# A change to a kernel

A Trainium2 kernel in raw Bass. Each change is traced through the code before it is run; then its result is given, and at the end why.

## The inputs

From the reference program:

~~~python
kernel_name = 'mk_perceiver_d2_seqx_r2_9d626f'
~~~

The reference program's inputs, by name, type and shape:

~~~text
x: float32 [8, 64, 512]
ctx_1024: float32 [8, 1601, 512]
mask_BxS2_bk0: bool [8, 1601]
L0_xattn_wq: float32 [512, 512]
L0_xattn_bq: float32 [512]
L0_xattn_wk: float32 [512, 512]
L0_xattn_bk: float32 [512]
L0_xattn_wv: float32 [512, 512]
L0_xattn_bv: float32 [512]
L0_xattn_wo: float32 [512, 512]
L0_xattn_bo: float32 [512]
L0_attn_Wq: float32 [16, 32, 32]
L0_attn_Wp: float32 [512, 512]
L0_attn_bp: float32 [512]
L0_ffn_gate_w: float32 [64, 512]
L0_ffn_gate_bias: float32 [64]
L0_ffn_Wg: float32 [64, 352, 512]
L0_ffn_Wu: float32 [64, 352, 512]
L0_ffn_Wd: float32 [64, 512, 352]
L0_ffn_Sg: float32 [704, 512]
L0_ffn_Su: float32 [704, 512]
L0_ffn_Sd: float32 [512, 704]
L1_xattn_Wq: float32 [512, 512]
L1_xattn_bq: float32 [512]
L1_xattn_Wkv: float32 [512, 1024]
L1_xattn_bkv: float32 [1024]
L1_xattn_Wo: float32 [512, 512]
L1_xattn_bo: float32 [512]
L1_attn_Wq: float32 [512, 512]
L1_attn_Wk: float32 [512, 512]
L1_attn_Wv: float32 [512, 512]
L1_attn_Wo: float32 [512, 512]
L1_attn_bo: float32 [512]
L1_ffn_rhs: float32 [512, 512]
~~~

## The kernel

This version passes the check below. Parts that the changes do not touch are left out, as marked.

~~~python
from contextlib import ExitStack
import numpy as np
import concourse.bass as bass
from concourse import mybir
F32 = mybir.dt.float32
F32R = mybir.dt.float32r
BF16 = mybir.dt.bfloat16
I32 = mybir.dt.int32
U32 = mybir.dt.uint32
U8 = mybir.dt.uint8
ALU = mybir.AluOpType
ACT = mybir.ActivationFunctionType
AX = mybir.AxisListType
RMAX = bass.bass_isa.ReduceOp.max
P = 128
B, S1, D, S2 = 8, 64, 512, 1601
T = B * S1
# ... lines 18 to 21 left out
E, I, TOPK, NG, TG = 64, 352, 8, 8, 4
# ... lines 23 to 39 left out
def perceiver(nc, a, out):
    acc = [nc.dram_tensor(f"moe_acc{i}", (T + P, D), F32, kind="Internal").ap() for i in range(2)]
    xrow = nc.dram_tensor("moe_rows", (T + P, D), F32, kind="Internal").ap()
    with ExitStack() as ctx:
# ... lines 44 to 49 left out
        with nc.sbuf_tensor("qbd", [P, NC, B, P], F32) as qbd:
# ... lines 51 to 53 left out
        causal = sb("causal", [P, S1])
# ... lines 55 to 71 left out
        with nc.sbuf_tensor("R0", [P, 13400], F32) as R0:
            pass
        R0_r = sb("R0_r", [P, 13400], F32R)
        S_N = 14200 + NT * D + 4 * NC * D
        with nc.sbuf_tensor("S", [P, S_N], F32) as S:
            pass
        S_r = sb("S_r", [P, S_N], F32R)
        R1 = S[:, 0:14200]
        slot_at = lambda i: 14200 + NT * D + i * NC * D
        square = lambda v, at, n: v[:, at:at + n * D].rearrange("p (t d) -> p t d", d=D)
        xn = square(S, 14200, NT)
        slot = [square(S, slot_at(i), NC) for i in range(4)]
        PS = ctx.enter_context(nc.psum_tensor("PS", [P, 8, 512], F32))
# ... lines 85 to 99 left out
        s64 = [m.view(NP, 2, S1) for _ in range(2)]
# ... lines 101 to 111 left out
        idle = Arena(flat(xnT[:, :, :]))
        wdn = [m.view(3, D), idle.view(3, D)] + [m.view(3, D) for _ in range(2)]
        m.view(NC, P)
        xg = [xn[:, k, :] for k in range(NBUF)]
        yrow = [x[:, k, :] for k in range(NBUF)]
        act_g = m.view(I)
        hid = m.view(I)
        hT = m.view(3, P)
        sgate = [m.view(I) for _ in range(2)]
        shid = [m.view(I) for _ in range(2)]
        shT = hT
        assert m.at <= 13400, m.at
        hi_at, lo_at = (10240, m.at - 4 * I), (m.at - 4 * I + NC * P, m.at - 4 * I + 2 * NC * P)
        xgT_hi = [Arena(R0_r, at).view(NC, P) for at in hi_at]
        xgT_lo = [Arena(R0_r, at).view(NC, P) for at in lo_at]
        assert lo_at[1] + NC * P <= 13400
        m = Arena(R1)
        iota128 = m.view(P)
        upper = m.view(P)
        ones = m.view(P)
        zero512 = m.view(D)
        scores = m.view(NT, E)
        choice = m.view(NT, E)
        tmp64 = m.view(NT, E)
        srt = m.view(NT, NG, 8)
        gsum = m.view(NT, NG)
        gtop = m.view(NT, 8)
        gidx = m.view(NT, 8).bitcast(U32)
        gidxf = m.view(NT, 8)
        eqg = m.view(NT, NG, TG)
        gmask = m.view(NT * NG)
        top8 = m.view(NT, 8)
        idx8 = m.view(NT, 8).bitcast(U32)
        idx8f = m.view(NT * 8)
        eq = m.view(NT, 8, E)
        sel = m.view(NT, E)
        slotm = m.view(NT, E)
        wsum = m.view(NT)
        wnorm = m.view(NT)
        wk = m.view(NT * 8)
        slk = m.view(NT * 8)
        sdiv = m.view(NT * 8)
        smod = m.view(NT * 8)
        tokv = m.view(NT * 8)
        cnt = m.view(E)
        ntile = m.view(E)
        cum = m.view(E)
        base = m.view(E)
        cmp64 = m.view(E)
        assert m.at <= H_EVEN, m.at
        m = Arena(R1, H_ODD)
        eqt = m.view(NT, 8, E)
        eqB = m.view(8, NCOL)
        assert m.at <= WGU1_AT, m.at
        oneA = [Arena(R1, H_ODD + i * 8 * P).view(8, P) for i in range(2)]
        twoB = [Arena(R1, 896 + i * 16 * NCOL).view(8, 2, NCOL) for i in range(2)]
        iotap = sb("iotap", [P, 1])
        pad_row = sb("pad_row", [P, 1])
        tok_id = sb("tok_id", [P, NT])
        idx_tab = sb("idx_tab", [P, NCOL], I32)
        w_tab = sb("w_tab", [P, NCOL])
        gcol = sb("gcol", [P, NBUF], I32)
        scol = sb("scol", [P, NBUF], I32)
        eot = sb("eot", [P, 2])
        eot_row = sb("eot_row", [1, P], I32)
        n_iter = sb("n_iter", [1, 1], I32)
        m = Arena(R0)
        vx = [m.view(KT_N, D // 2) for _ in range(2)]
        x_odd = Arena(R0, m.at).view(NT, D)
        sx = [m.view(S2) for _ in range(4)]
        assert m.at <= 13400, m.at
        def chunks(region, at):
            return [region[:, at + NC * k0:at + NC * (k0 + w)].rearrange("p (c k) -> p c k", c=NC)
                    for (k0, _), w in zip(KC, KW)]
        SP = KT_N * P
        ctx_raw, ctx_lo, ctx_hi = chunks(R1, 0), chunks(S_r, 0), chunks(S_r, NC * SP)
        assert WGU1_AT >= NC * (SP + KC[3][0]) and WGU1_AT + NC * 2 * I <= 14200
        qraw, qzero = (R1[:, 2 * NC * SP + i * P:2 * NC * SP + (i + 1) * P] for i in range(2))
        kh = [[sb(f"kh{i}{half}", [P, KN[3]], F32R) for half in "hl"] for i in range(2)]
        qb = [[sb(f"qb{i}{half}", [P, P], F32R) for half in "hl"] for i in range(2)]
# ... lines 192 to 198 stand in the diff
        spread = sb("spread", [P, P])
        zsum = sb("zsum", [P, S1])
        nmx = sb("nmx", [P, 2])
        rsx = sb("rsx", [P, 2])
        rix = sb("rix", [P, 2])
        m = Arena(R0)
        rhs = m.view(NC, D)
        rabs = m.view(D)
        rscale = m.view(D)
        lscale = m.view(NT)
        linv = m.view(NT)
        rtmp = m.view(NC, D)
        rq = m.view(NC, D // 2).bitcast(BF16)
        lq = m.view(NC, T // 2).bitcast(BF16)
        ld_x = sem("ld_x"); ld_l0kv = [sem(f"ld_l0kv{c}") for c in range(NC)]; ld_vb0 = sem("ld_vb0"); ld_bo0 = sem("ld_bo0"); ld_l0v = sem("ld_l0v"); ld_l0q = sem("ld_l0q"); ld_l0o = sem("ld_l0o")
        ld_bias = sem("ld_bias"); ld_small = sem("ld_small"); ld_p = sem("ld_p"); ld_boa = sem("ld_boa")
        ld_gate = sem("ld_gate"); ld_sh = sem("ld_sh"); ld_l1q = sem("ld_l1q"); ld_l1o = sem("ld_l1o")
        ld_l1a = sem("ld_l1a"); ld_l1ao = sem("ld_l1ao"); ld_bo1 = sem("ld_bo1"); ld_boa1 = sem("ld_boa1")
        ld_rhs = sem("ld_rhs"); ld_wkv = sem("ld_wkv"); ld_vb1 = sem("ld_vb1")
        consts = sem("consts"); pool_seq = sem("pool_seq"); dve_seq = sem("dve_seq")
        mv_ready = sem("mv_ready"); rstd_ready = sem("rstd_ready"); xn_ready = sem("xn_ready"); xt_made = sem("xt_made"); xT_ready = sem("xT_ready")
        xb_ready = sem("xb_ready"); q_made = sem("q_made"); q_ready = sem("q_ready")
        k_made = sem("k_made"); k_ready = sem("k_ready"); v_made = sem("v_made"); v_ready = sem("v_ready")
        sc_made = sem("sc_made"); sm_ready = sem("sm_ready"); p_ready = sem("p_ready"); pn_ready = sem("pn_ready")
        pt_made = sem("pt_made"); pt_act = sem("pt_act"); pv_made = sem("pv_made")
        zt_ready = sem("zt_ready")
        pj_made = sem("pj_made"); x_ready = sem("x_ready")
        wbd_ready = sem("wbd_ready"); zpad_set = sem("zpad_set"); rix_ready = sem("rix_ready"); dve_x = sem("dve_x")
        dve_seq3 = sem("dve_seq3"); dve_seq4 = sem("dve_seq4"); pool_seq4 = sem("pool_seq4")
        ff_x = sem("ff_x"); ff_y = sem("ff_y")
        lg_made = sem("lg_made"); lg_exp = sem("lg_exp"); sel_ready = sem("sel_ready"); rank_made = sem("rank_made")
        ab_ready = sem("ab_ready"); tab_made = sem("tab_made"); eot_ready = sem("eot_ready")
        eot_made = sem("eot_made"); tables = sem("tables"); n_ready = sem("n_ready"); rows_out = sem("rows_out"); acc_out = sem("acc_out")
        sh_g = sem("sh_g"); sh_u = sem("sh_u"); sh_silu = sem("sh_silu"); sh_h = sem("sh_h")
        sh_t = sem("sh_t"); sh_ht = sem("sh_ht"); sh_d = sem("sh_d"); sh_y = sem("sh_y")
        w_gu = [sem(f"w_gu{k}") for k in range(NBUF)]; w_dn = [sem(f"w_dn{k}") for k in range(NBUF)]; g_made = sem("g_made"); u_made = sem("u_made")
        silu_ready = sem("silu_ready"); h_ready = sem("h_ready"); ht_made = sem("ht_made")
        ht_ready = sem("ht_ready"); xg_loaded = [sem(f"xg_loaded{k}") for k in range(NBUF)]; xg_made = sem("xg_made")
        xg_ready = sem("xg_ready"); xl_ready = sem("xl_ready"); wh_ready = sem("wh_ready"); wl_ready = sem("wl_ready"); y_made = sem("y_made"); y_ready = sem("y_ready"); y_added = [sem(f"y_added{i}") for i in range(2)]
        gcol_set = sem("gcol_set"); scol_set = sem("scol_set"); acc_in = sem("acc_in")
        ctx_ld = [sem(f"ctx_ld{c}") for c in range(4)]
        mask_ld = sem("mask_ld"); mask_set = sem("mask_set"); mask_part = sem("mask_part")
        w_hi = sem("w_hi"); w_lo = sem("w_lo"); hi_ready = sem("hi_ready"); lo_ready = sem("lo_ready"); lo0_ready = sem("lo0_ready")
        pads_set = sem("pads_set"); kx_made = sem("kx_made"); kh_ready = sem("kh_ready"); kl_ready = sem("kl_ready"); vx_made = sem("vx_made"); vx_ready = sem("vx_ready")
        q_taken = sem("q_taken"); qh_set = sem("qh_set"); ql_ready = sem("ql_ready"); sx_made = sem("sx_made"); sx_read = sem("sx_read"); sx_max = sem("sx_max")
        px_ready = sem("px_ready"); ptx_made = sem("ptx_made"); ptx_act = sem("ptx_act"); ptx_dve = sem("ptx_dve")
        pvx_made = sem("pvx_made"); rx_made = sem("rx_made"); spread_set = sem("spread_set"); zs_ready = sem("zs_ready"); seq_c = sem("seq_c"); zx_ready = sem("zx_ready")
        xx_ready = sem("xx_ready")
        rq_ready = sem("rq_ready"); lq_made = sem("lq_made"); lq_ready = sem("lq_ready")
        ff_made = sem("ff_made"); rabs_ready = sem("rabs_ready"); rmax_ready = sem("rmax_ready"); out_done = sem("out_done")
        pj1_made = sem("pj1_made")
        class Chain:
            def __init__(self, eng, s):
                self.eng, self.s, self.n = eng, s, 0
            def __call__(self, ins):
                ins.then_inc(self.s, 1)
                self.n += 1
                self.eng.wait_ge(self.s, self.n)
        def count(eng, value):
            return value if isinstance(value, int) else eng.snap(eng.to_reg(value))
        MV = [0, NT, 2 * NT, 3 * NT, 3 * NT + 1, 4 * NT + 1]
        tile = lambda t: slice(t * P, (t + 1) * P)
        def ln_stats(link, t):
            link(nc.vector.bn_stats(st[:, t, :], x[:, t, :]))
            link(nc.vector.bn_aggr(mv[:, t, :], st[:, t, :]))
            nc.vector.tensor_scalar(rstd[:, t:t + 1], mv[:, t, 1:2], EPS, None, ALU.add).then_inc(mv_ready, 1)
        def ln_scale(dve, n, t):
            dve.wait_ge(rstd_ready, MV[n] + t + 1)
            nc.vector.tensor_scalar(xn[:, t, :], x[:, t, :], mv[:, t, 0:1], rstd[:, t:t + 1],
                                    ALU.subtract, ALU.mult).then_inc(xn_ready, 1)
        def ln_pow(pool, n, t):
            pool.wait_ge(mv_ready, MV[n] + t + 1)
            nc.gpsimd.tensor_tensor(rstd[:, t:t + 1], rstd[:, t:t + 1], neg_half[:, t:t + 1],
                                    ALU.pow).then_inc(rstd_ready, 1)
        def out_bias(pool, n, t):
            pool.wait_ge(xn_ready, NT * n + t + 1)
            nc.gpsimd.tensor_tensor(x[:, t, :], x[:, t, :], bias_r[:, :], ALU.add).then_inc(xb_ready, 1)
        def ln_dve(dve, link, n):
            for t in range(NT):
                last = nc.vector.bn_stats(st[:, t, :], x[:, t, :])
# ... lines 279 to 302 left out
        def turned_copy(eng, copy, n, t, bank):
            eng.wait_ge(xt_made, NT * n + t + 1)
            copy(xnT[:, :, tile(t)], PS[:, bank, :].rearrange("p (c k) -> p c k", c=NC)).then_inc(xT_ready, 1)
        def xt_copy(eng, copy, n, tiles):
            for t in tiles:
                turned_copy(eng, copy, n, t, t)
        def q_pe(pe, w, n, L, bank=4):
# ... lines 310 to 315 left out
        def q_dve(dve, L, bias, bank=4):
            for dc in range(NC):
                dve.wait_ge(q_made, NC * L + dc + 1)
                src = PS[:, bank + dc, :].rearrange("p (b q) -> p b q", b=B)
                for h in range(2):
                    last = nc.vector.tensor_scalar(qbd[:, dc, :, h * S1:(h + 1) * S1], src, bias_c[:, bias, dc:dc + 1],
# ... lines 322 to 331 left out
        def heads_apart(src, t):
            src = src.rearrange("p c (b q) -> p c b q", b=2)
            for h in range(2):
                last = nc.vector.tensor_scalar(qbd[:, :, 2 * t:2 * t + 2, h * S1:(h + 1) * S1], src,
                                               halfmask[:, h:h + 1], None, ALU.mult)
            return last
        def scores_of(pe, k, t):
            if k:
                pe.wait_ge(sm_ready, k)
            for par in range(2):
                b = 2 * t + par
                for m in (0, 4, 1, 5, 2, 6, 3, 7):
                    r, dc = 64 * (m // 4), m % 4
                    c0 = (2 * dc + par) * S1
                    last = nc.tensor.matmul(PS[:, SC_B + m // 4, c0:c0 + S1],
                                            qbd[r:r + 64, dc, b, :], kT[r:r + 64, dc, b * S1:(b + 1) * S1],
# ... lines 348 to 359 left out
        def p_times_v(pe, k, t):
            pe.wait_ge(pt_act, k + 1)
            for g in range(4):
                for par in range(2):
                    r = slice(64 * par, 64 * par + 64)
                    for dc in range(NC):
                        v0 = (4 * dc + g) * HD
                        last = nc.tensor.matmul(PS[HD * dc:HD * dc + HD, ZT_B + par, g * S1:(g + 1) * S1],
                                                v64[r, t, v0:v0 + HD],
                                                pT64[k % 2][r, 4 * (g // 2) + dc, S1 * (g % 2):S1 * (g % 2) + S1],
# ... lines 370 to 383 left out
        def pt_copy(act, k):
# ... lines 385 to 387 left out
            nc.scalar.copy(pT64[k % 2].rearrange("p (a b) c -> p a (b c)", a=2),
                           PS[:, PT_B:PT_B + 2, :]).then_inc(pt_act, 1)
        def zt_copy(act, k, t):
            act.wait_ge(pv_made, k + 1)
            nc.scalar.copy(xnT[:, :, tile(t)].rearrange("p g (a q) -> p a g q", a=2),
                           PS[:, ZT_B:ZT_B + 2, 0:NC * S1].rearrange("p a (g q) -> p a g q", g=NC)).then_inc(zt_ready, 1)
        def shifted(dve, link, k, masked):
# ... lines 395 to 397 left out
            src = PS[:, SC_B:SC_B + 2, :].rearrange("p a (r b k) -> p (a r) b k", b=2, k=S1)
            sv, mx = s64[k % 2], smx[:, k % 2, :].rearrange("p (a b) -> p a b", a=NP)
            if masked:
                link(nc.vector.tensor_tensor(sv, src, causal[:, :].unsqueeze(1).unsqueeze(1)
                                             .to_broadcast([P, NP, 2, S1]), ALU.add))
                src = sv
            link(nc.vector.tensor_reduce(mx, src, AX.X, ALU.max))
            nc.vector.tensor_tensor(sv, src, mx.unsqueeze(3).to_broadcast([P, NP, 2, S1]),
                                    ALU.subtract).then_inc(sm_ready, 1)
        def normed(dve, link, k):
# ... lines 408 to 411 left out
            nc.vector.tensor_tensor(sv, sv, rinv[:, :].rearrange("p (a b) -> p a b", a=NP).unsqueeze(3)
                                    .to_broadcast([P, NP, 2, S1]), ALU.mult).then_inc(pn_ready, 1)
# ... lines 414 to 454 left out
        def first_pool(pool):
# ... lines 456 to 461 left out
            for h in range(2):
                r = slice(64 * h, 64 * h + 64)
                link(nc.gpsimd.affine_select(out=causal[r, :], in_=causal[r, :], compare_op=ALU.is_ge, fill=NEG,
                                             base=0, pattern=[[-1, S1]], channel_multiplier=1))
# ... lines 466 to 701 left out
        def shared_ht(act, k):
# ... lines 703 to 705 left out
            nc.scalar.copy(shT[:, 0:2, :], PS[:, 6, 0:2 * P].rearrange("p (a b) -> p a b", a=2))
            nc.scalar.copy(shT[0:96, 2, :], PS[0:96, 6, 2 * P:3 * P]).then_inc(sh_ht, 1)
        def first_act(act):
# ... lines 709 to 713 left out
            def rows_c(n, t):
                turned_copy(act, nc.scalar.copy, n, t, T_B)
            def keys_c(t):
                act.wait_ge(q_made, NT + t + 1)
                nc.scalar.copy(kT[:, :, tile(t)], PS[:, Q_B, :].rearrange("p (c k) -> p c k", c=NC)
                               ).then_inc(k_ready, 1)
            def values_c(t):
                act.wait_ge(v_made, NT + t + 1)
                nc.scalar.copy(v64[:, t, :], PS[:, T_B, :]).then_inc(v_ready, 1)
# ... lines 723 to 780 left out
            for k in range(1, 6):
                shared_silu(k)
                shared_ht(act, k - 1)
                if k == 2:
                    act.wait_ge(ld_wkv, 32)
                    for i in range(2):
                        nc.scalar.copy(wkv_hi[i], slot[1 + 2 * i][:, :, :]).then_inc(w_hi, 1)
# ... lines 788 to 793 left out
        def first_dve(dve):
# ... lines 795 to 803 left out
            def queries_b(L, t):
                if L == 0:
                    dve.wait_ge(q_made, t + 1)
                    dve.wait_ge(ld_bias, 16)
                    for dc in range(NC):
                        src = PS[:, Q_B, dc * P:(dc + 1) * P].rearrange("p (b q) -> p b q", b=2)
                        for h in range(2):
                            last = nc.vector.tensor_scalar(qbd[:, dc, 2 * t:2 * t + 2, h * S1:(h + 1) * S1], src,
# ... lines 812 to 1029 left out
        KTS = [[kt for kt in range(KT_N) if kt // 4 == tg] for tg in range(4)]
# ... lines 1031 to 1081 left out
                pool.wait_ge(q_taken, 4 * b + dc + 1)
                nc.gpsimd.tensor_tensor(hi[:, :], qraw[:, :], qzero[:, :], ALU.add).then_inc(qh_set, 1)
                pool.wait_ge(qh_set, 4 * b + dc + 1)
                nc.gpsimd.tensor_tensor(lo[:, :], qraw[:, :], hi[:, :].bitcast(F32),
                                        ALU.subtract).then_inc(ql_ready, 1)
                pool.wait_ge(ql_ready, 4 * b + dc + 1)
            pool.wait_ge(pads_set, 3)
            pool.wait_ge(q_ready, 3 * NC)
            take_q(0, 0, 0)
            take_q(0, 1, 0)
            pool.wait_ge(ld_bo1, 16)
            add_out_bias(pool, 3)
            for dc in (2, 3):
                pool.wait_ge(sx_made, 8 * (dc - 1))
                take_q(0, dc, 0)
            for b in range(1, B):
                pool.wait_ge(q_ready, 3 * NC)
                pool.wait_ge(sx_made, 32 * b - 8)
                take_q(b, 0, b)
                for c in range(4):
                    ctx_rest(b, c)
                for dc in (1, 2, 3):
                    pool.wait_ge(sx_made, 32 * b + 8 * (dc - 1))
                    take_q(b, dc, b)
        def xattn_pe(pe):
            def group(b, dc, w):
                kind, i = w
                at, bank, made = group_of(b, dc, w), bank_of(b, dc, w), plan(b, dc)
                need = chunk_of(w)
                if dc == 3 and need > max([-1] + [chunk_of(v) for v in made[:made.index(w)]]):
                    if made is not PRE_MADE:
                        pe.wait_ge(lo_ready, 2 + 4 * b + need + 1)
                    elif need < 2:
                        pe.wait_ge(lo_ready, need + 1)
                    else:
                        pe.wait_ge(lo0_ready, need - 1)
                if not (made is PRE_MADE and made.index(w) < 2):
                    dc2, (kind2, i2) = (dc, made[made.index(w) - 2]) if made is PRE_MADE else GROUPS[at - 2]
                    b2 = b if at >= 2 else b - 1
                    if kind2 == "k":
                        pe.wait_ge(kl_ready, 4 * key_half(b2, dc2) + i2 + 1)
                    else:
                        pe.wait_ge(vx_ready, KT_N * value_unit(b2, dc2) + i2 + 1)
                if kind == "k":
                    n = KN[i]
                    f0 = (dc + 1) % 4 * P
                    for cc in range(NC):
                        for w3, x3 in ((wkv_hi, ctx_hi), (wkv_lo, ctx_hi), (wkv_hi, ctx_lo)):
                            last = nc.tensor.matmul(PS[:, bank, 0:n], w3[0][:, cc, f0:f0 + P],
                                                    x3[i][:, cc, 0:n],
                                                    start=(cc == 0 and w3 is wkv_hi and x3 is ctx_hi),
                                                    stop=(cc == NC - 1 and x3 is ctx_lo))
                    last.then_inc(kx_made, 1)
                else:
                    f0, k0 = (0 if dc == 3 else 256), i * P - KC[need][0]
                    for cc in range(NC):
                        for w3, x3 in ((wkv_hi, ctx_hi), (wkv_hi, ctx_lo), (wkv_lo, ctx_hi)):
                            last = nc.tensor.matmul(PS[:, bank, 0:256], x3[need][:, cc, k0:k0 + P],
                                                    w3[1][:, cc, f0:f0 + 256],
                                                    start=(cc == 0 and w3 is wkv_hi and x3 is ctx_hi),
                                                    stop=(cc == NC - 1 and w3 is wkv_lo))
                    last.then_inc(vx_made, 1)
            def score(b, dc, c):
                h, n = key_half(b, dc), KN[c]
                if c == 0:
                    pe.wait_ge(ql_ready, h + 1)
                pe.wait_ge(kl_ready, 4 * h + c + 1)
                if not (isinstance(b, int) and b < 0 and c == 0):
                    pe.wait_ge(sx_read, 8 * h + 2 * c)
                (qh, ql), (kh_, kl_) = qb[(dc + 1) % 2], kh[c % 2]
                for q3, k3 in ((qh, kh_), (qh, kl_), (ql, kh_)):
                    for p in range(2):
                        r = 64 * p
                        last = nc.tensor.matmul(PS[:, p, 0:n], q3[r:r + 64, :], k3[r:r + 64, 0:n],
                                                start=(q3 is qh and k3 is kh_), stop=(q3 is ql))
                        if q3 is ql:
                            last.then_inc(sx_made, 1)
            def token(b, dc, w):
                if w[0] == "s":
                    score(b, dc, w[1])
# ... lines 1162 to 1169 stand in the diff
                                               sx[2 * (dc % 2) + p][:, kt * P:kt * P + n], ident[:, :])
                last.then_inc(ptx_made, 1)
            def pv(b, dc, tg):
                u, hf = 4 * b + dc, dc // 2
                pe.wait_ge(ptx_act, 4 * u + tg + 1)
                pe.wait_ge(ptx_dve, 4 * u + tg + 1)
                if tg == 0:
                    pe.wait_ge(zx_ready, u + 1)
                    if dc % 2 == 0:
                        pe.wait_ge(vx_ready, KT_N * (2 * b + hf + 1))
                for i, kt in enumerate(KTS[tg]):
                    n = rows(kt)
# ... lines 1182 to 1188 stand in the diff
            def sums(b, dc):
                pe.wait_ge(spread_set, 4 * b + dc + 1)
                nc.tensor.matmul(PS[:, 5, 0:S1], spread[:, :], same_q[:, :], start=True, stop=True).then_inc(rx_made, 1)
            def project(t):
                if t == 0:
                    pe.wait_ge(vx_ready, KT_N * 2 * B)
                    pe.wait_ge(kl_ready, 4 * 4 * B)
                    pe.wait_ge(ld_l1o, 128)
                pe.wait_ge(zx_ready, min(8 * t + 9, 4 * B))
                if t >= 2:
                    pe.wait_ge(xx_ready, t - 1)
                for jh in range(4):
                    last = nc.tensor.matmul(PS[:, 6 + t % 2, :], xnT[:, jh, t * P:(t + 1) * P],
                                            slot[2][:, jh, :], start=(jh == 0), stop=(jh == 3))
                last.then_inc(pj1_made, 1)
            def unit(b, dc, more=True):
                share = SLOTS[dc] if more else [[]] * 5
# ... lines 1206 to 1213 stand in the diff
                        sums(b, dc)
                    for w in share[tg + 1]:
# ... lines 1216 to 1221 stand in the diff
                token(-1, 3, w)
            xt_pe(pe, 3)
            pe.wait_ge(ld_l1q, 16)
            q_pe(pe, wq1, 3, 2, bank=0)
            pe.wait_ge(pads_set, 3)
            for w in PRE[1]:
                token(-1, 3, w)
            for b in range(B - 1):
                for dc in range(4):
                    unit(b, dc)
            for dc in range(3):
                unit(B - 1, dc)
            unit(B - 1, 3, more=False)
            pe.wait_ge(zx_ready, 4 * B + 1)
            project(NT - 1)
        def ctx_high(b, c):
            nc.scalar.wait_ge(ctx_ld[c], 16 * (b + 1))
            n = KC[c][1]
            nc.scalar.copy(ctx_hi[c][:, :, 0:n], ctx_raw[c][:, :, 0:n]).then_inc(hi_ready, 1)
        def xattn_act(act):
            def key_high(b, dc, c):
                h, n = key_half(b, dc), KN[c]
                act.wait_ge(kx_made, 4 * h + c + 1)
                f = (dc + 1) % 4
                nc.scalar.activation(kh[c % 2][0][:, 0:n], PS[:, bank_of(b, dc, ("k", c)), 0:n], ACT.Identity,
                                     bias=bias_c[:, 3, f:f + 1]).then_inc(kh_ready, 1)
            def token(b, dc, w):
                if w[0] == "k":
                    key_high(b, dc, w[1])
            def ex(h, dc, p):
                act.wait_ge(sx_max, 2 * h + p + 1)
                v = sx[2 * (dc % 2) + p][:, 0:S2]
                nc.scalar.activation(v, v, ACT.Exp, scale=SC, bias=nmx[:, p:p + 1],
                                     accum_out=rsx[:, p:p + 1]).then_inc(px_ready, 1)
            def unit(b, dc, more=True):
                u = 4 * b + dc
                share = SLOTS[dc] if more else [[]] * 5
                fetch = dc == 2 and b < B - 1
                for w in share[0]:
                    token(b, dc, w)
# ... lines 1262 to 1268 stand in the diff
                    for w in share[tg + 1]:
                        token(b, dc, w)
                    if fetch and tg in (0, 1):
                        ctx_high(b + 1, tg + 1)
                if more:
                    for p in range(2):
                        ex(u + 1, dc + 1, p)
            ctx_high(0, 2)
            ctx_high(0, 3)
            for w in PRE[0]:
                token(-1, 3, w)
            xt_copy(act, nc.scalar.copy, 3, (0, 2))
            for w in PRE[1]:
                token(-1, 3, w)
            for p in range(2):
                ex(0, 0, p)
            for b in range(B - 1):
                for dc in range(4):
                    unit(b, dc)
            for dc in range(3):
                unit(B - 1, dc)
            unit(B - 1, 3, more=False)
        def xattn_dve(dve):
            link = Chain(dve, dve_seq3)
            seq = dve_x
            def v_out(b, dc, i):
                n, hf = rows(i), 0 if dc == 3 else 1
                dve.wait_ge(vx_made, KT_N * value_unit(b, dc) + i + 1)
                nc.vector.tensor_tensor(vx[hf][0:n, i, :], PS[0:n, bank_of(b, dc, ("v", i)), 0:256],
                                        vbias[0:n, hf * 256:hf * 256 + 256], ALU.add).then_inc(vx_ready, 1)
            def key_low(b, dc, c):
                n, f = KN[c], (dc + 1) % 4
                hi, lo = kh[c % 2]
                dve.wait_ge(kh_ready, 4 * key_half(b, dc) + c + 1)
                nc.vector.scalar_tensor_tensor(out=lo[:, 0:n], in0=PS[:, bank_of(b, dc, ("k", c)), 0:n],
                                               scalar=bias_c[:, 3, f:f + 1], in1=hi[:, 0:n].bitcast(F32),
                                               op0=ALU.add, op1=ALU.subtract).then_inc(kl_ready, 1)
            def masked(b, dc, c):
                h, (k0, n) = key_half(b, dc), KC[c]
                for p in range(2):
                    made = count(dve, 8 * h + 2 * c + p + 1)
                    dve.wait_ge(ld_vb1, 16)
                    dve.wait_ge(sx_made, made)
                    nc.vector.tensor_tensor_reduce(out=sx[2 * ((dc + 1) % 2) + p][:, k0:k0 + n], in0=PS[:, p, 0:n],
                                                   in1=maskadd[:, k0:k0 + n], scale=1.0, scalar=-3e38, op0=ALU.add,
                                                   op1=ALU.max, accum_out=mx4[:, p, c:c + 1]).then_inc(sx_read, 1)
                if c == 3:
                    for p in range(2):
                        dve.wait_ge(sx_read, 8 * h + 7 + p)
                        nc.vector.tensor_reduce(nmx[:, p:p + 1], mx4[:, p, :], AX.X, ALU.max).then_inc(seq, 1)
                        dve.wait_ge(seq, 2 * h + p + 1)
                        nc.vector.tensor_scalar(nmx[:, p:p + 1], nmx[:, p:p + 1], -SC, None,
                                                ALU.mult).then_inc(sx_max, 1)
            def token(b, dc, w):
                {"k": key_low, "v": v_out, "s": masked}[w[0]](b, dc, w[1])
            def set_mask(b, c):
                k0, n = KC[c]
                dve.wait_ge(mask_ld, 16 * (b + 1))
                done, value = (mask_set, b + 1) if c == 3 else (mask_part, 3 * b + c + 1)
                nc.vector.tensor_scalar(maskadd[:, k0:k0 + n], mask8[:, k0:k0 + n], NEG, None,
                                        ALU.mult).then_inc(done, 1)
                dve.wait_ge(done, value)
            def project_out(t):
                dve.wait_ge(xb_ready, 2 * NT + 1)
                dve.wait_ge(pj1_made, t + 1)
                nc.vector.tensor_tensor(x[:, t, :], x[:, t, :], PS[:, 6 + t % 2, :], ALU.add).then_inc(xx_ready, 1)
            def unit(b, dc, more=True):
                u = 4 * b + dc
                share = SLOTS[dc] if more else [[]] * 5
                for w in share[0]:
                    token(b, dc, w)
                dve.wait_ge(px_ready, 2 * u + 2)
                nc.vector.reciprocal(rix[:, :], rsx[:, :]).then_inc(rix_ready, 1)
                dve.wait_ge(rix_ready, u + 1)
                nc.vector.tensor_tensor(spread[:, :].rearrange("p (a m) -> p a m", a=2),
                                        own_head[:, :, :, :].rearrange("p a h d -> p a (h d)"),
                                        rix[:, :].unsqueeze(2).to_broadcast([P, 2, 2 * HD]),
                                        ALU.mult).then_inc(spread_set, 1)
# ... lines 1347 to 1353 stand in the diff
                    for w in share[tg + 1]:
                        token(b, dc, w)
                    if not more and tg < 3:
                        project_out(tg)
                dve.wait_ge(rx_made, u + 1)
                dve.wait_ge(pvx_made, u + 1)
                nc.vector.tensor_copy(zsum[:, :], PS[:, 5, 0:S1]).then_inc(zs_ready, 1)
                dve.wait_ge(zs_ready, u + 1)
                nc.vector.tensor_tensor(xnT[:, dc, tokens(b)], PS[:, 4, 0:S1], zsum[:, :], ALU.mult).then_inc(zx_ready, 1)
            def tokens(b):
                return slice(S1 * b, S1 * b + S1) if isinstance(b, int) else bass.ds(S1 * b, S1)
            nc.vector.memset(own_head[:, :, :, :], 0.0).then_inc(seq_c, 1)
            dve.wait_ge(seq_c, 1)
            for h in range(2):
                nc.vector.memset(own_head[S1 * h:S1 * h + S1, :, h, :], 1.0)
            nc.vector.tensor_tensor(same_q[:, :], ident[:, 0:S1], ident[:, S1:P], ALU.add).then_inc(zx_ready, 1)
            for c in (2, 3):
                n = KC[c][1]
                dve.wait_ge(hi_ready, c + 1)
                nc.vector.tensor_tensor(ctx_lo[c][:, :, 0:n], ctx_raw[c][:, :, 0:n],
                                        ctx_hi[c][:, :, 0:n].bitcast(F32), ALU.subtract).then_inc(lo0_ready, 1)
            for c in range(4):
                set_mask(0, c)
            dve.wait_ge(ld_vb1, 16)
            for w in PRE[0]:
                token(-1, 3, w)
            dve.wait_ge(acc_in, 32)
            for t in range(NT):
                last = nc.vector.tensor_tensor(x[:, t, :], x[:, t, :], x_odd[:, t, :], ALU.add)
            link(last)
            ln_dve(dve, link, 3)
            xt_copy(dve, nc.vector.tensor_copy, 3, (1, 3))
            q_dve(dve, 2, 2, bank=0)
            for w in PRE[1]:
                token(-1, 3, w)
            for b in range(B - 1):
                for dc in range(4):
                    unit(b, dc)
            for dc in range(3):
                unit(B - 1, dc)
            unit(B - 1, 3, more=False)
            project_out(NT - 1)
            dve.wait_ge(xx_ready, NT)
        def last_sync(sp):
            sp.wait_ge(pvx_made, 4 * B)
            sp.dma_start(rhs, a["l1_rhs"]).then_inc(ld_rhs, 16)
            for t in range(NT):
                sp.wait_ge(ff_x, t + 1)
                sp.dma_start(out[t * P:(t + 1) * P, :], x[:, t, :]).then_inc(out_done, 16)
            sp.wait_ge(out_done, 16 * NT)
        def last_pool(pool):
            ln_pow(pool, 4, 0)
            ln_pow(pool, 4, 1)
            ln_pow(pool, 4, 2)
            ln_pow(pool, 4, 3)
            pool.wait_ge(ld_boa1, 16)
            out_bias(pool, 4, 0)
            out_bias(pool, 4, 1)
            pool.wait_ge(rabs_ready, 1)
            nc.gpsimd.partition_all_reduce(rscale, rabs, P, RMAX).then_inc(rmax_ready, 1)
            out_bias(pool, 4, 2)
            out_bias(pool, 4, 3)
            for t in range(NT):
                ln_pow(pool, 5, t)
        def last_pe(pe):
            def rows_t(t):
                if t:
                    pe.wait_ge(xT_ready, 4 * NT + t)
                    pe.wait_ge(k_ready, 2 * NT + t)
                else:
                    pe.wait_ge(xx_ready, NT)
                rows_turned(pe, 4, t, T_B)
            def queries(t):
                pe.wait_ge(xT_ready, 4 * NT + t + 1)
                pe.wait_ge(q_ready, 3 * NT + t)
                pe.wait_ge(ld_l1a, 48)
                features_of_tile(slot[3], t, Q_B).then_inc(q_made, 1)
            def keys(t):
                pe.wait_ge(xT_ready, 4 * NT + t + 1)
                pe.wait_ge(ld_l1a, 48)
# ... lines 1434 to 1513 left out
        def last_act(act):
            def rows_c(t):
                turned_copy(act, nc.scalar.copy, 4, t, T_B)
            def keys_c(t):
                act.wait_ge(k_made, NT + t + 1)
                nc.scalar.copy(kT[:, :, tile(t)], PS[:, T_B, :].rearrange("p (c k) -> p c k", c=NC)
                               ).then_inc(k_ready, 1)
            def values_c(t):
                act.wait_ge(v_made, 2 * NT + t + 1)
                nc.scalar.copy(v64[:, t, :], PS[:, O_B, :]).then_inc(v_ready, 1)
# ... lines 1524 to 1529 left out
            def ints_c(t):
                act.wait_ge(xt_made, 5 * NT + t + 1)
                nc.scalar.copy(lq[:, :, tile(t)], PS[:, T_B, :].rearrange("p (c k) -> p c k", c=NC)
# ... lines 1533 to 1644 left out
        def weights_high(r, k):
# ... lines 1646 to 1649 left out
            for h in range(2):
                c = slice(GU_HALF * h, GU_HALF * h + GU_HALF)
                nc.scalar.copy(wgu_hi[k % 2][:, c, :, :], wgu[k][:, c, :, :]).then_inc(wh_ready, 1)
# ... lines 1653 to 1659 left out
        with nc.Block() as block:
# ... lines 1661 to 1824 left out
            def _(act):
                def rows_high(r, k):
# ... lines 1827 to 1830 left out
                    nc.scalar.copy(xgT_hi[k % 2].rearrange("p a b -> p (a b)"), PS[:, 4, :]).then_inc(xg_ready, 1)
# ... lines 1832 to 1925 left out
def kernel(**inputs):
# ... lines 1927 to 1937 left out
    laid = {
        "x": g["x"].reshape(NT, P, D).transpose(1, 0, 2),
        "ctx0": ctxT[:, :, :S1].reshape(B, NC, P, S1).transpose(2, 1, 0, 3).reshape(P, NC, T),
# ... lines 1941 to 1970 left out
    return r.results[0]["out_0"].reshape(B, S1, D)
~~~

## The check

Each version is built for the chip and then run in the instruction-level simulator with its race detector on. The run must end, and the outputs must be finite and agree with the reference within bounds. A version can fail by a data race, a semaphore race, a deadlock, NaN or inf, wrong values, a read of memory that it has not written, or a refusal by the build. The simulator fills memory that was never written with NaN and refuses most reads of bytes that still belong to an earlier tile. The race detector takes semaphore waits and drains, with what follows from them, as order. Queue order serves between TensorE's matmuls and transposes, except in the row-tile case below; on another engine it does not order a compute instruction's write after an earlier compute instruction's read, whatever the distance. It also counts as data races, when nothing orders them, two engines on one PSUM bank and 32-partition quadrant, reads included; two matmuls from different row tiles of one tiling mode into one bank and quadrant; and two Pool instructions in which different Q7 cores both read or both write the same 16 partitions, the cores being counted from each operand's start partition. A wait on an engine's compute instruction covers its earlier compute instructions. Most reads of SBUF or PSUM bytes last written under another tensor's name are refused, padding included.

## Change 1, to the kernel above

~~~diff
--- before.py
+++ after.py
@@ -192,7 +192,8 @@
         wkv_hi, wkv_lo = ([square(S_r, slot_at(i), NC) for i in ii] for ii in ((0, 2), (1, 3)))
         m = Arena(R0, 13400 - NC * D)
         wq1 = m.view(NC, D)
-        pTx = [S[:, 14200 + i * 4 * P:14200 + (i + 1) * 4 * P].rearrange("p (a b) -> p a b", a=4) for i in range(2)]
+        pTx = [[S[:, 14200 + i * 4 * P:14200 + (i + 1) * 4 * P].rearrange("p (a b) -> p a b", a=4)
+                for i in (2 * turn, 2 * turn + 1)] for turn in range(2)]
         mx4 = sb("mx4", [P, 2, 4])
         same_q = sb("same_q", [P, S1])
         own_head = sb("own_head", [P, 2, 2, HD])
@@ -1162,8 +1163,11 @@
                 else:
                     group(b, dc, w)
             def turn_p(b, dc, p, tg):
+                u = 4 * b + dc
                 if tg == 0:
-                    pe.wait_ge(px_ready, 2 * (4 * b + dc) + p + 1)
+                    pe.wait_ge(px_ready, 2 * u + p + 1)
+                if u or tg:
+                    pe.wait_ge(ptx_dve if p else ptx_act, 4 * u + tg)
                 for i, kt in enumerate(KTS[tg]):
                     n = rows(kt)
                     last = nc.tensor.transpose(PS[0:n, 2 + p, i * P:(i + 1) * P],
@@ -1182,7 +1186,7 @@
                     for g in range(4):
                         c0 = 128 * (dc % 2) + HD * g
                         last = nc.tensor.matmul(PS[HD * g:HD * g + HD, 4, 0:S1], vx[hf][0:n, kt, c0:c0 + HD],
-                                                pTx[g // 2][0:n, i, S1 * (g % 2):S1 * (g % 2) + S1],
+                                                pTx[tg % 2][g // 2][0:n, i, S1 * (g % 2):S1 * (g % 2) + S1],
                                                 start=(kt == 0), stop=(kt == KT_N - 1))
                 if tg == 3:
                     last.then_inc(pvx_made, 1)
@@ -1206,8 +1210,9 @@
                 for w in share[0]:
                     token(b, dc, w)
                 for tg in range(4):
-                    if tg:
-                        pv(b, dc, tg - 1)
+                    if tg == 2:
+                        pv(b, dc, 0)
+                        pv(b, dc, 1)
                     turn_p(b, dc, 0, tg)
                     turn_p(b, dc, 1, tg)
                     if tg == 3:
@@ -1216,6 +1221,7 @@
                         token(b, dc, w)
                     if not more and tg < 3:
                         project(tg)
+                pv(b, dc, 2)
                 pv(b, dc, 3)
             pe.wait_ge(w_lo, 2)
             for w in PRE[0]:
@@ -1262,7 +1268,7 @@
                 for tg in range(4):
                     n, w = (P, 4 * P) if tg < 3 else (rows(KT_N - 1), P)
                     act.wait_ge(ptx_made, 8 * u + 2 * tg + 1)
-                    nc.scalar.copy(pTx[0][0:n, :, :].rearrange("p a b -> p (a b)")[:, 0:w],
+                    nc.scalar.copy(pTx[tg % 2][0][0:n, :, :].rearrange("p a b -> p (a b)")[:, 0:w],
                                    PS[0:n, 2, 0:w]).then_inc(ptx_act, 1)
                     if fetch and tg in (0, 3):
                         ctx_high(b + 1, tg)
@@ -1347,7 +1353,7 @@
                 for tg in range(4):
                     n, w = (P, 4 * P) if tg < 3 else (rows(KT_N - 1), P)
                     dve.wait_ge(ptx_made, 8 * u + 2 * tg + 2)
-                    nc.vector.tensor_copy(pTx[1][0:n, :, :].rearrange("p a b -> p (a b)")[:, 0:w],
+                    nc.vector.tensor_copy(pTx[tg % 2][1][0:n, :, :].rearrange("p a b -> p (a b)")[:, 0:w],
                                           PS[0:n, 3, 0:w]).then_inc(ptx_dve, 1)
                     if more and dc == 3:
                         set_mask(b + 1, tg)
~~~

### Trace

1. Hunks in order.
 - (a) `pTx` becomes `pTx[turn][p]`: four 512-column views of `S` from 14200, two before.
 - (b) `turn_p` gains waits on `ptx_act` (p=0) or `ptx_dve` (p=1) at `4 * u + tg`; it writes PSUM banks 2 and 3.
 - (c) `pv` reads `pTx[tg % 2][g // 2]` and accumulates in bank 4.
 - (d) In the PE `unit`, `pv` 0 and 1 move to the start of tg 2.
 - (e) `pv` 2 joins `pv` 3 after the loop.
 - (f) ACT copies bank 2 to `pTx[tg % 2][0]`.
 - (g) DVE copies bank 3 to `pTx[tg % 2][1]`.

2. Bytes of (a). T = 8·64 = 512 tokens, hence NT = 4, and `xn = square(S, 14200, NT)` covers 14200 to 16247. The views for turn 0 are 14200–14711 and 14712–15223, and for turn 1 15224–15735 and 15736–16247. The last ends where `slot_at(0)` = 14200 + 2048 = 16248 begins. Do the new columns meet `wkv_hi`/`wkv_lo` or the `ctx` chunks? The former start at 16248; `ctx_hi` ends at 2·4·13·128 = 13312 and `qraw`/`qzero` at 13568. No overlap, and no allocation grows.

3. The new bytes are `xn[:, 2:4, :]`. Is their earlier content still needed? Layer norm 3 writes `xn` on DVE under `S`; the PE reads it in `xt_pe(pe, 3)`, issued before any `unit`. The first turn-1 write, on ACT at u=0, tg=1, waits `ptx_made` >= 8·0+2·1+1 = 3, set by a PE transpose after `xt_pe`. A wait on a PE instruction covers earlier ones, so both the PE read and, through its own waits, the DVE write of `xn` precede the copy. The DVE copy waits 4 likewise.

4. After the phase `xn` is written again by layer norm 4. DVE first runs `project_out(NT - 1)`, which waits `pj1_made` >= 4; PE issues that increment in `project(NT - 1)` after the last `pv(7,3,3)`. Every read of `pTx` is therefore ordered ahead, and the ACT writes are ordered through the PE's `ptx_act` wait. The name stays `S` throughout.

5. Index agreement. ACT writes p=0, DVE writes p=1; `pv` takes `g // 2`, so g=0,1 read p=0 and g=2,3 read p=1, as before. For tg=3 the only tile is kt=12 with n = 1601−1536 = 65 rows, w=128. `pv` reads rows 0:65, i=0, columns up to 128 of turn 1: exactly what was just copied. The remaining rows and columns hold stale tg=1 data and are not read. For tg 0 to 2 all 128 rows and 4 tiles are written before the read.

6. PSUM banks 2 and 3. Formerly `pv(tg-1)` stood between turn tg−1 and turn tg and waited on both copies. What replaces it? At u=0: tg=0 has no ptx wait, tg=1 waits >= 1, tg=2 >= 2, tg=3 >= 3. At u=1, tg=0 it waits >= 4, all copies of unit 0. At u=31, tg=3 it waits >= 127. ACT and DVE each increment once per tg, so value 4u+tg means that the previous copy out of that very bank has finished. p=0 touches only bank 2, read by ACT; p=1 only bank 3, read by DVE. The single-sided wait is the right one for each bank.

7. For u=0, tg=0: banks 0 to 3 were read by `q_dve(dve, 2, 2, bank=0)`. `turn_p` waits `px_ready` >= 1, from ACT's `ex(0,0,0)`, which waits `sx_max` from DVE, issued and ordered after scores on the queries that `q_dve` made. That chain is unchanged and covers the banks.

8. Reuse of `pTx` inside a unit. tg=2 copies overwrite turn 0. PE order is turn 0, turn 1, `pv` 0, `pv` 1, turn 2. ACT waits `ptx_made` >= 8u+5, on a transpose after `pv` 0, so its reads are done. tg=3 overwrites turn 1 after >= 8u+7, after `pv` 1. The next unit's tg=0 copy waits 8(u+1)+1, issued after `pv` 2 and 3. Each write-after-read is closed by `ptx_made`.

9. Read-after-write: `pv` keeps `pe.wait_ge(ptx_act, 4 * u + tg + 1)` and the DVE twin. For `pv` 1 that is 4u+2, copies of tg=1; for `pv` 3, 4u+4.

10. Can the moved waits deadlock? PE at turn 1 waits DVE's tg=0 copy. DVE reaches it after share[0], the reciprocal and `spread`; the copy precedes DVE's share[1], while PE's share[1] is issued before turn 1. So DVE's copy needs only PE work already issued: `ptx_made` 8u+2. The same holds at tg=2 and 3. ACT copies tg, then does its share, with its `fetch` work on `ctx_ld` before it, after it or both; its copy of tg+1 needs share[tg+1] keys, which PE issued before turn tg+1. The `pv` 0,1 block at tg=2 needs copies of tg=1, which DVE reaches after its share[1], whose PE parts are issued. At the end, `pv` 2,3 need copies of tg=2,3, which stand before share[4] on both engines.

11. `zx_ready` >= u+1 moved from before turn 1 to before turn 2. DVE gives it at the end of unit u−1, before its tg=0 copy of unit u, so it cannot block. DVE ends unit u on `rx_made` and `pvx_made` >= u+1; PE gives both without any DVE work after that point. In the last unit `project(2)` waits `xx_ready` >= 1 and DVE's `project_out(0)` precedes it at tg=0, needing only `pj1_made` 1.

12. Bank 4: does a group stay open too long, or overlap a read? `start=(kt == 0)` falls in `pv` 0 and stop in `pv` 3, in order; the four g outputs lie in four quadrants. The Trainium skill's page on PSUM says a `first_mm` clears only its bank and written quadrants, so bank 5's `sums` between them does not disturb bank 4. DVE's previous read of bank 4 is ordered by `zx_ready`. All K sizes are 128 or 65, so no different row tiles arise. `bank_of` is left out, but the position of every group token relative to the turns is unaltered, and bank 4 was open across share tokens before too.

13. `vx` and `sx`: `pv` now runs later, so could a later `v_out` overwrite `vx`? With dc=3 it writes `vx[0]` while `pv` reads `vx[1]`; dc=0 or 1 writes `vx[1]` while `pv` reads `vx[0]`. On crossing units, a token of (b,0) follows `pv(b-1,3,3)` in PE order, and `v_out` waits that token's `vx_made`. `SLOTS` is left out; a value token at dc=2 would rewrite a half under use. Its printed wait `vx_ready` >= KT_N(2b+2) at dc=2 shows all of that half due before `pv`. The `sx` reads are in `turn_p`, whose place is kept. `rhs` waits `pvx_made` 32, still the last read of `vx`.

14. Legality: the transposes, copies and matmul operand shapes are unchanged; the nested comprehension yields [turn][p]. `u` in `turn_p` is a Python integer, since units run from `range`.

15. The riskiest access is the copy over columns 15224–16247 and its reuse; `ptx_made` waits after `xt_pe` and after `pv` 1 close both ends. The new `turn_p` waits replace the lost bank protection exactly. No fault remains, so the forecast is a pass, with slight doubt for the left-out slot plan.

Verdict before the run: it passes the check (chance of passing: 94 in 100).

### Result

The version passed the check. It also gave the right result on a Trainium2 chip.

## Why change 1 passed

A near version failed with a data race:

~~~text
PsumBankConflict: PSUM bank conflict (core 0): PE WRITE(PS) and the earlier Activation READ(PS) both use PSUM bank 2, partitions 0-31, and nothing orders them: the earlier instruction is Activation instruction #409 and engine PE is only synchronized with Activation instructions through #408.
Prior Instruction I-12486 : ACT TensorCopy wait:S[ptx_made]>=1 out=[dt.float32@S_set+14200:[[24440, 128], [1, 512]]] in=[dt.float32@PS_set+1024:[[4096, 128], [1, 512]]]  update:S[ptx_act]++1
[cut]
~~~

From that version to this one:

~~~diff
--- before.py
+++ after.py
@@ -1164,6 +1164,9 @@
                     group(b, dc, w)
             def turn_p(b, dc, p, tg):
+                u = 4 * b + dc
                 if tg == 0:
-                    pe.wait_ge(px_ready, 2 * (4 * b + dc) + p + 1)
+                    pe.wait_ge(px_ready, 2 * u + p + 1)
+                if u or tg:
+                    pe.wait_ge(ptx_dve if p else ptx_act, 4 * u + tg)
                 for i, kt in enumerate(KTS[tg]):
                     n = rows(kt)
~~~

The change takes `pv(b, dc, tg - 1)` away from before turns 1 and 3; `pv(b, dc, 1)` still stands before turn 2. That call's waits on both copies had also kept the next transposes off PSUM banks 2 and 3 while ACT and DVE read them.

The protection is now `pe.wait_ge(ptx_dve if p else ptx_act, 4 * u + tg)`. Each copy engine increments once per `tg`, so this value means that the previous copy out of that bank has finished. At u=0, tg=1, p=0, PE waits for `ptx_act` 1.

The near version's diff lacks only this wait. Its message names ACT #409, which waits `ptx_made` >= 1, reads `PS_set+1024` (bank 2), writes `S_set+14200` and increments `ptx_act`: the first copy. PE was synchronised only through #408. The PE write is not identified by id; likely it is the first `tg` 1 transpose into bank 2. The rule, from the check and the message, is that two engines on one bank and quadrant need an order; the Trainium skill's PSUM page says the same of the hardware.

Reuse of the SBUF buffers holds separately: a `tg` 2 copy waits `ptx_made` >= 8u+5 or 8u+6, on transposes issued after `pv(b, dc, 0)`; `tg` 3 follows `pv(b, dc, 1)`.

The trace in hindsight. The forecast was right. Step 6 decided it: it saw that the removed `pv` had ordered the bank reuse, and counted the replacing waits, 1, 2, 3 at u=0 and 127 at u=31, tg=3.

Step 1(d) is false in saying that `pv` 0 and 1 move: `pv` 1 already stood at the start of tg 2, and only `pv` 0 moves there. No later step rests on it.

Step 11 is false in saying `project_out(0)` was "needing only pj1_made 1". It also has `dve.wait_ge(xb_ready, 2 * NT + 1)`, which is 9; the finding stands.

Step 13 rested partly on the left-out `SLOTS` plan, and step 12 on the left-out `bank_of`. The pass shows that neither led to a failure in this simulated run, and the separate chip run gave the right result.

To carry over. When a consumer is moved away from between two writes of a PSUM bank, check whether its waits also ordered the bank's readers before the next write, and count the wait that replaces them for each bank.
